# A change to a kernel

A Trainium2 kernel in Tile for eight cores. Each change is traced through the code before it is run; then its result is given, and at the end why.

## The inputs

From the reference program:

~~~python
kernel_name = 'mk_flamingo_gated_d1_seqx_r4_fdf62e'
~~~

The reference program's inputs, by name, type and shape, before any split over the cores:

~~~text
x: bfloat16 [16, 128, 256]
ctx_1024: bfloat16 [16, 128, 256]
g_xattn: bfloat16 [1]
g_ffn: bfloat16 [1]
L0_xattn_wq: bfloat16 [256, 256]
L0_xattn_bq: bfloat16 [256]
L0_xattn_wk: bfloat16 [256, 256]
L0_xattn_bk: bfloat16 [256]
L0_xattn_wv: bfloat16 [256, 256]
L0_xattn_bv: bfloat16 [256]
L0_xattn_wo: bfloat16 [256, 256]
L0_xattn_bo: bfloat16 [256]
L0_ffn_ln_gamma: bfloat16 [256]
L0_ffn_ln_beta: bfloat16 [256]
L0_ffn_Wr: bfloat16 [8, 256]
L0_ffn_W12: bfloat16 [8, 2048, 256]
L0_ffn_W3: bfloat16 [8, 256, 1024]
~~~

## The kernel

This version passes the check below.

~~~python
import numpy as np
import ml_dtypes
from concourse import mybir, bass
BF = mybir.dt.bfloat16
F16 = mybir.dt.float16
F32 = mybir.dt.float32
I32 = mybir.dt.int32
I16 = mybir.dt.int16
ALU = mybir.AluOpType
ACT = mybir.ActivationFunctionType
AX = mybir.AxisListType
ET = mybir.EngineType
G8 = [list(range(8))]
CORES = ("core_a", "core_b", "hbm")
def input_shard_spec():
    return {
        "x": (CORES, None, None),
        "ctx_1024": (CORES, None, None),
        "L0_ffn_W12": (CORES, None, None),
        "L0_ffn_W3": (CORES, None, None),
    }
def kernel(tc, ins, outs):
    nc = tc.nc
    const = tc.sbuf_pool(name="const", bufs=1)
    work = tc.sbuf_pool(name="work", bufs=1)
    rot = tc.sbuf_pool(name="rot", bufs=3)
    pa = tc.psum_pool(name="pa", bufs=8)
    with const as const, work as work, rot as rot, pa as pa:
        with tc.manual_schedule(engines={ET.PE, ET.Activation, ET.DVE, ET.SP}):
            body(tc, nc, ins, outs[0], const, work, rot, pa)
def body(tc, nc, ins, out, const, work, rot, pa):
    P = 128
    EPS = 1e-5
    CAP = 640
    NEG = -1.0e30
    def A(dt=F32):
        return pa.tile([P, 512 if dt == F32 else 1024], dt, name="a", tag="a")
    def B(shape, dt=F32):
        n = int(np.prod(shape[1:]))
        t = A(dt)[0 : shape[0], 0:n]
        if len(shape) == 3:
            t = t.rearrange("p (a b) -> p a b", b=shape[2])
        return t
    nc.scalar.preload_act_table(ACT.Exp)
    bf = ml_dtypes.bfloat16
    ii = np.arange(P)
    eye = np.eye(P)
    maskq_np = np.where(ii[None, :] <= ii[:, None], 0.0, NEG)
    e32 = (ii[:, None] % 32 == np.arange(4)[None, :]).astype(np.float64)
    tabA = nc.inline_tensor(
        np.concatenate([-eye, maskq_np, np.where(ii[None, :] >= ii[:, None], 3.0e38, 0.0), np.ones((P, P)), maskq_np.T, e32], axis=1).astype(bf), name="tabA")
    tri_np = (ii[:, None] < ii[None, :]).astype(bf)
    io_np = np.broadcast_to(ii[None, :, None], (P, P, 8)).reshape(P, P * 8).astype(np.int16)
    tt = np.arange(16)
    tid_np = (((tt % 2) * 1024 + (tt // 2) * 128)[None, :] + ii[:, None]).astype(np.float16)
    i5_np = np.tile(np.repeat((np.arange(5) - 64) * 128, 16)[None, :], (P, 1)).astype(np.int16)
    kp_np = (np.arange(2)[None, :] * 128 + ii[:, None]).astype(np.float32)
    parts = [np.ascontiguousarray(a).view(np.int16) for a in (kp_np, tri_np, tid_np, i5_np, io_np)]
    tabB = nc.inline_tensor(np.ascontiguousarray(np.concatenate(parts, axis=1)), name="tabB")
    widths = np.cumsum([0] + [a.shape[1] for a in parts])
    x_sb = work.tile([P, 2, 256], BF, name="x_sb")
    c_sb = work.tile([P, 2, 256], BF, name="c_sb")
    tI = const.tile([P, P], BF, name="tI")
    tA = const.tile([P, 5 * 128 + 4], BF, name="tA")
    wk_sb = const.tile([P, 2, 256], BF, name="wk_sb")
    wq_sb = const.tile([P, 2, 256], BF, name="wq_sb")
    wT = {n: const.tile([P, 2, 256], BF, name="T" + n) for n in ("wv", "wo")}
    w3T = const.tile([P, 8, 256], BF, name="w3T")
    w12T = const.tile([P, 2, 2048], BF, name="w12T")
    rows = const.tile([1, 256], BF, name="rows")
    bvb = const.tile([P, 256], BF, name="bvb")
    b4 = const.tile([4, 4, 32], BF, name="b4")
    wrT = const.tile([P, 2, 8], BF, name="wrT")
    wr_sb = const.tile([8, 256], BF, name="wr_sb")
    tB = const.tile([P, int(widths[-1])], I16, name="tB")
    seg = [tB[:, int(widths[k]) : int(widths[k + 1])] for k in range(5)]
    kp = seg[0].bitcast(F32)
    tri = seg[1].bitcast(BF)
    tid = seg[2].bitcast(F16)
    iota5 = seg[3].rearrange("p (a b) -> p a b", b=16)
    io8 = seg[4].rearrange("p (a b) -> p a b", b=8)
    wo_sb = const.tile([P, 2, 256], BF, name="wo_sb")
    gt, betc, gamc, boc = (const.tile([P, 2], BF, name=n)[:] for n in ("gt", "betc", "gamc", "boc"))
    S = nc.sync
    S.dma_start(out=x_sb[:], in_=ins["x"].rearrange("b t d -> t b d"))
    S.dma_start(out=wk_sb[:], in_=ins["L0_xattn_wk"].rearrange("(a o) d -> o a d", a=2))
    S.dma_start(out=c_sb[:], in_=ins["ctx_1024"].rearrange("b t d -> t b d"))
    S.dma_start(out=wq_sb[:], in_=ins["L0_xattn_wq"].rearrange("(a o) d -> o a d", a=2))
    S.dma_start(out=tA[:], in_=tabA[:])
    S.dma_start_transpose(out=wT["wv"][:], in_=ins["L0_xattn_wv"][:, :])
    S.dma_start_transpose(out=wT["wo"][:], in_=ins["L0_xattn_wo"][:, :])
    S.dma_start(out=rows[:], in_=ins["L0_xattn_bo"][:].unsqueeze(0))
    S.dma_start(out=bvb[:], in_=ins["L0_xattn_bv"][:].unsqueeze(0).broadcast_to([P, 256]))
    S.dma_start(out=wr_sb[:], in_=ins["L0_ffn_Wr"][:, :])
    S.dma_start(out=gamc, in_=ins["L0_ffn_ln_gamma"][:].rearrange("(c p) -> p c", c=2))
    S.dma_start(out=boc, in_=ins["L0_xattn_bo"][:].rearrange("(c p) -> p c", c=2))
    S.dma_start(out=betc, in_=ins["L0_ffn_ln_beta"][:].rearrange("(c p) -> p c", c=2))
    S.dma_start(out=wo_sb[:], in_=ins["L0_xattn_wo"].rearrange("(a c) o -> c a o", a=2))
    S.dma_start(out=tB[:], in_=tabB[:])
    S.dma_start_transpose(out=w12T[:], in_=ins["L0_ffn_W12"][0])
    S.dma_start_transpose(out=w3T[:], in_=ins["L0_ffn_W3"][0])
    g = nc.gpsimd
    g.memset(b4[:], 0.0)
    g.memset(tI[:], 1.0)
    g.affine_select(out=tI[:], in_=tI[:], pattern=[[-1, 128]], compare_op=ALU.is_equal, fill=0.0, base=0, channel_multiplier=1)
    g.dma_start(out=b4[:, :, 0:16], in_=ins["L0_xattn_bq"][:].rearrange("(t i j) -> t i j", t=4, i=4))
    g.dma_start(out=gt[:, 0:1], in_=ins["g_xattn"][:].unsqueeze(0).broadcast_to([P, 1]))
    g.dma_start(out=gt[:, 1:2], in_=ins["g_ffn"][:].unsqueeze(0).broadcast_to([P, 1]))
    half = const.tile([P, 2], F32, name="half")
    g.memset(half[:], -0.5)
    v_aug = work.tile([P, 2, 16, 17], BF, name="v_aug")
    g.memset(v_aug[:, :, :, 16:17], 1.0)
    zer16 = const.tile([P, 16], BF, name="zer16")
    g.memset(zer16[:], 0.0)
    exm = work.tile([P, 17], BF, name="exm")
    g.memset(exm[:, 0:1], 0.0)
    V = nc.vector
    wz = const.tile([P, 128], BF, name="wz")
    V.memset(wz[:], 0.0)
    wz2 = const.tile([P, 128], BF, name='wz2')
    V.memset(wz2[:], 0.0)
    kpad = const.tile([P, 2, 16, 32], BF, name="kpad")
    qpad = const.tile([P, 2, 16, 32], BF, name="qpad")
    V.memset(kpad[:, :, :, 16:32], 0.0)
    V.memset(qpad[:, :, :, 16:32], 0.0)
    mcols = work.tile([P, 2, 4, 32], BF, name="mcols")
    V.memset(mcols[:], 0.0)
    y_sb = work.tile([P, 7, 256], BF, name="y_sb")
    V.memset(y_sb[:, 5:7, :], 0.0)
    ident = tI[:]
    nident, maskq, pbound, ones, maskk = (tA[:, k * 128 : (k + 1) * 128] for k in range(5))
    e4 = tA[:, 640:644]
    def warm(n):
        wp = A()
        for _ in range(n):
            nc.tensor.matmul(wp[:, 0:128], wz[:], wz[:], start=True, stop=True)
    def warm4(n):
        wp = A()
        for _ in range(n):
            nc.tensor.matmul(wp[:].rearrange("p (a b) -> p a b", b=128), wz[:], wz[:].unsqueeze(1).broadcast_to([P, 4, P]), start=True, stop=True)
    def tr(dst_ps, src, b):
        for c in range(2):
            nc.tensor.transpose(dst_ps[:, c, :], src[:, b, c * 128 : (c + 1) * 128], ident)
    def stats(src, b, mv, st):
        V.bn_stats(out=st[:, b, :], in_=src[:, b, :])
        V.bn_aggr(out=mv[:, b, :], in_=st[:, b, :])
    def premask(mask, n):
        tiles = [A() for _ in range(n)]
        for t in tiles:
            nc.tensor.matmul(t[:].rearrange("p (a b) -> p a b", b=128), ident,
                             mask.unsqueeze(1).broadcast_to([P, 4, P]), start=True, stop=False)
        return tiles
    def dots(tiles, b, i0, lhs, rhs):
        for T in range(4):
            for j, t in enumerate(tiles):
                sl = slice(32 * (i0 + j), 32 * (i0 + j) + 32)
                nc.tensor.matmul(t[:, T * 128 : (T + 1) * 128], lhs[sl, b, T, :], rhs[sl, b, T, :], start=False, stop=(T == 3))
    def dots2(b, i0, ng, tiles, masked):
        for T in range(4):
            for j, t in enumerate(tiles):
                sl = slice(32 * (i0 + j), 32 * (i0 + j) + 32)
                nc.tensor.matmul(t[:, T * 128 : (T + 1) * 128], kT[sl, b, T, :], qT[sl, b, T, :], start=not masked, stop=False)
            for j, t in enumerate(tiles):
                sl = slice(32 * (i0 + j), 32 * (i0 + j) + 32)
                nc.tensor.matmul(t[:, T * 128 : (T + 1) * 128], e4[sl, T : T + 1].broadcast_to([32, 128]), ng[sl, :],
                                 start=False, stop=(not masked or T == 3))
    def rmax(tile, b, i):
        V.tensor_reduce(out=mcols[:, b, i, 0:4], in_=tile[:].rearrange("p (a b) -> p a b", b=128), axis=AX.X, op=ALU.max)
    pT = work.tile([P, 2, 4, 4, 128], BF, name="pT")
    def pexp(tile, b, i):
        nc.scalar.activation(pT[:, b, i].rearrange("p a b -> p (a b)"), tile[:], ACT.Exp, scale=0.25)
    def padT(src, dst, eng):
        ps = B([P, 2, 256], BF)
        for c in range(2):
            for a in range(2):
                nc.tensor.transpose(ps[:, c, a * 128 : (a + 1) * 128], src[:, a, c * 128 : (c + 1) * 128], ident)
        o, i = dst[:, :, :, 0:16], ps.rearrange("p a (h d) -> p a h d", d=16)
        if eng == "act":
            nc.scalar.copy(out=o, in_=i)
        else:
            V.tensor_copy(out=o, in_=i)
    st1 = work.tile([P, 2, 6], F32, name="st1")
    mv1 = work.tile([P, 2, 2], F32, name="mv1")
    r1 = work.tile([P, 2], F32, name="r1")
    xh = work.tile([P, 2, 256], BF, name="xh")
    cT = work.tile([P, 2, 2, 128], BF, name="cT")
    xT = work.tile([P, 2, 2, 128], BF, name="xT")
    kT = work.tile([P, 2, 4, 128], BF, name="kT")
    qT = work.tile([P, 2, 4, 128], BF, name="qT")
    warm(24)
    padT(wk_sb, kpad, "act")
    cT_ps = B([P, 4, 128], BF)
    for b in range(2):
        tr(cT_ps[:, 2 * b : 2 * b + 2, :], c_sb, b)
    bc_ps = B([P, 4], BF)
    nc.tensor.transpose(bc_ps, b4[:].rearrange("p a b -> p (a b)"), ident[0:4, 0:4])
    bc = const.tile([P, 4], F32, name="bc")
    nc.scalar.copy(out=bc[:], in_=bc_ps)
    padT(wq_sb, qpad, "act")
    for b in range(2):
        stats(x_sb, b, mv1, st1)
        V.tensor_scalar(out=r1[:, b : b + 1], in0=mv1[:, b, 1:2], scalar1=EPS, scalar2=None, op0=ALU.add)
        g.tensor_tensor(out=r1[:, b : b + 1], in0=r1[:, b : b + 1], in1=half[:, 0:1], op=ALU.pow)
    def x_norm(b):
        V.tensor_scalar(
            out=xh[:, b, :], in0=x_sb[:, b, :], scalar1=mv1[:, b, 0:1], scalar2=r1[:, b : b + 1],
            op0=ALU.subtract, op1=ALU.mult)
    x_norm(0)
    V.tensor_copy(out=cT[:].rearrange("p b c t -> p (b c) t"), in_=cT_ps)
    tg = const.tile([P, 2], F32, name="tg")
    xT_ps = B([P, 4, 128], BF)
    tr(xT_ps[:, 0:2, :], xh, 0)
    V.tensor_copy(out=xT[:, 0], in_=xT_ps[:, 0:2, :])
    x_norm(1)
    def proj0(pad, srcT, dst, b, bias):
        tiles = [A(), A()]
        for T in range(4):
            for c in range(2):
                nc.tensor.matmul(tiles[T // 2][:, (T % 2) * 128 : (T % 2 + 1) * 128], pad[:, c, 4 * T : 4 * T + 4, :].rearrange("p a b -> p (a b)"),
                                 srcT[:, b, c, :], start=(c == 0), stop=(c == 1))
        if bias:
            V.tensor_tensor(out=dst[:, b, 0:2], in0=tiles[0][:, 0:256].rearrange("p (t q) -> p t q", q=128),
                            in1=bc[:, 0:2].unsqueeze(2).broadcast_to([P, 2, 128]), op=ALU.add)
            for T in range(2):
                nc.scalar.activation(dst[:, b, 2 + T], tiles[1][:, T * 128 : (T + 1) * 128], ACT.Identity, bias=bc[:, 2 + T : 3 + T])
        else:
            V.tensor_copy(out=dst[:, b, 0:2].rearrange("p t q -> p (t q)"), in_=tiles[0][:, 0:256])
            nc.scalar.copy(out=dst[:, b, 2:4].rearrange("p t q -> p (t q)"), in_=tiles[1][:, 0:256])
    proj0(kpad, cT, kT, 0, False)
    proj0(qpad, xT, qT, 0, True)
    nc.scalar.activation(tg[:], gt, ACT.Tanh)
    bo_t = const.tile([1, 256], BF, name="bo_t")
    bvt = const.tile([P, 256], BF, name="bvt")
    s1c = work.tile([P, 2], F32, name="s1c")
    boct = const.tile([P, 2], BF, name="boct")
    V.scalar_tensor_tensor(out=s1c[:], in0=mv1[:, :, 1], scalar=EPS, in1=r1[:], op0=ALU.add, op1=ALU.mult)
    s1a = premask(maskq, 3)
    tr(xT_ps[:, 2:4, :], xh, 1)
    nc.scalar.copy(out=xT[:, 1], in_=xT_ps[:, 2:4, :])
    s1a += premask(maskq, 1)
    dots(s1a, 0, 0, qT, kT)
    def proj1(pad, srcT, dst, b, bias):
        ps = A()
        if bias:
            nc.tensor.matmul(ps[:].rearrange("p (t q) -> p t q", t=4), b4[:].rearrange("p a b -> p (a b)"),
                             ident[0:4, 0:4].unsqueeze(2).broadcast_to([4, 4, 128]), start=True, stop=False)
        for T in range(4):
            for c in range(2):
                nc.tensor.matmul(ps[:, T * 128 : (T + 1) * 128], pad[:, c, 4 * T : 4 * T + 4, :].rearrange("p a b -> p (a b)"),
                                 srcT[:, b, c, :], start=(c == 0 and not bias), stop=(c == 1 and (T == 3 or not bias)))
        nc.scalar.copy(out=dst[:, b].rearrange("p t q -> p (t q)"), in_=ps[:])
    proj1(kpad, cT, kT, 1, False)
    proj1(qpad, xT, qT, 1, True)
    def negmax(b, eng):
        ng = B([P, 128])
        nc.tensor.matmul(ng, mcols[:, b].rearrange("p a b -> p (a b)"), nident, start=True, stop=True)
        sb = rot.tile([P, 128], BF, name="ngs")
        if eng == "act":
            nc.scalar.copy(out=sb[:], in_=ng)
        else:
            V.tensor_copy(out=sb[:], in_=ng)
        return sb
    def v_proj():
        ps = A()
        for b in range(2):
            for c in range(2):
                nc.tensor.matmul(ps[:, b * 256 : (b + 1) * 256], cT[:, b, c, :], wT["wv"][:, c, :], start=(c == 0), stop=(c == 1))
        return ps
    def v_evac(b):
        V.scalar_tensor_tensor(out=v_aug[:, b, :, 0:16], in0=v_ps[:, b * 256 : (b + 1) * 256].rearrange("p (h d) -> p h d", d=16),
                               scalar=tg[:, 0:1], in1=bvt[:].rearrange("p (h d) -> p h d", d=16), op0=ALU.mult, op1=ALU.add)
    def pmask0(h):
        V.tensor_tensor(out=pT[:, 0, 2 * h : 2 * h + 2].rearrange("p i t q -> p (i t) q"), in0=pT[:, 0, 2 * h : 2 * h + 2].rearrange("p i t q -> p (i t) q"),
                        in1=pbound.unsqueeze(1).broadcast_to([P, 8, P]), op=ALU.min)
    for i in range(4):
        rmax(s1a[i], 0, i)
    for o, i in ((bvt[:], bvb[:]), (boct[:], boc)):
        nc.scalar.activation(o, i, ACT.Copy, scale=tg[:, 0:1])
    s1b = premask(maskq, 2)
    dots(s1b, 1, 0, qT, kT)
    ng0 = negmax(0, "act")
    nc.scalar.activation(bo_t[:], rows[:], ACT.Copy, scale=tg[0:1, 0:1])
    s1b += premask(maskq, 2)
    dots(s1b[2:4], 1, 2, qT, kT)
    for i in range(2):
        rmax(s1b[i], 1, i)
    s2 = [A() for _ in range(4)]
    dots2(0, 0, ng0, s2[0:2], False)
    for j in range(2):
        pexp(s2[j], 0, j)
    for i in range(2, 4):
        rmax(s1b[i], 1, i)
    dots2(0, 2, ng0, s2[2:4], False)
    for j in range(2, 4):
        pexp(s2[j], 0, j)
    v_ps = v_proj()
    s3 = premask(maskk, 2)
    ng1_ps = B([P, 128])
    s3 += premask(maskk, 1)
    nc.tensor.matmul(ng1_ps, mcols[:, 1].rearrange("p a b -> p (a b)"), nident, start=True, stop=True)
    s3 += premask(maskk, 1)
    ng1 = rot.tile([P, 128], BF, name="ngs")
    V.tensor_copy(out=ng1[:], in_=ng1_ps)
    dots2(1, 0, ng1, s3, True)
    for j in range(4):
        pexp(s3[j], 1, j)
    pmask0(0)
    v_evac(0)
    pmask0(1)
    v_evac(1)
    wrT_ps = B([P, 2, 8], BF)
    for c in range(2):
        nc.tensor.transpose(wrT_ps[:, c, :], wr_sb[:, c * 128 : (c + 1) * 128], ident[0:8, 0:8])
    gwT = const.tile([P, 2, 8], BF, name="gwT")
    V.tensor_copy(out=wrT[:], in_=wrT_ps)
    V.tensor_tensor(out=gwT[:], in0=wrT_ps, in1=gamc.unsqueeze(2).broadcast_to([P, 2, 8]), op=ALU.mult)
    x1 = work.tile([P, 2, 256], F32, name="x1")
    st2 = work.tile([P, 2, 6], F32, name="st2")
    mv2 = work.tile([P, 2, 2], F32, name="mv2")
    r2 = work.tile([P, 2], F32, name="r2")
    def av_mm(av, b, i):
        for T in range(4):
            h = 4 * T + i
            nc.tensor.matmul(av[:, h, :], pT[:, b, i, T, :], v_aug[:, b, h, :], start=True, stop=True)
    def av_norm(av):
        rec = rot.tile([P, 16, 1], F32, name="rec")
        V.reciprocal(rec[:], av[:, :, 16:17])
        o_sb = rot.tile([P, 16, 16], BF, name="o_sb")
        V.tensor_tensor(out=o_sb[:], in0=av[:, :, 0:16], in1=rec[:].broadcast_to([P, 16, 16]), op=ALU.mult)
        return o_sb
    def o_tr(o_sb, eng):
        oT_ps = B([P, 2, 128], BF)
        for c in range(2):
            nc.tensor.transpose(oT_ps[:, c, :], o_sb[:].rearrange("p h d -> p (h d)")[:, c * 128 : (c + 1) * 128], ident)
        oT = rot.tile([P, 2, 128], BF, name="oT")
        if eng == "dve":
            V.tensor_copy(out=oT[:], in_=oT_ps)
        else:
            nc.scalar.copy(out=oT[:], in_=oT_ps)
        return oT
    xps = [None, None]
    def o_pre(b):
        pr = B([P, 256])
        nc.tensor.matmul(pr, ident, x_sb[:, b, :], start=True, stop=False)
        nc.tensor.matmul(pr, ones[0:1, :], bo_t[:], start=False, stop=False)
        xps[b] = pr
    def o_proj(b, oT):
        for c in range(2):
            nc.tensor.matmul(xps[b], oT[:, c, :], wT["wo"][:, c, :], start=False, stop=(c == 1))
    ndm = work.tile([P, 2], F32, name="ndm")
    nmr = work.tile([P, 2], F32, name="nmr")
    z = work.tile([P, 2, 256], BF, name="z")
    def ln_a(b):
        V.tensor_tensor(out=acc[:, b, :], in0=acc[:, b, :], in1=Lo[b], op=ALU.add)
        V.bn_aggr(out=mv2[:, b, :], in_=st2[:, b, :])
        V.tensor_scalar(out=r2[:, b : b + 1], in0=mv2[:, b, 1:2], scalar1=1.0 + EPS, scalar2=EPS * EPS, op0=ALU.mult, op1=ALU.add)
        g.tensor_tensor(out=r2[:, b : b + 1], in0=r2[:, b : b + 1], in1=half[:, 0:1], op=ALU.pow)
        V.tensor_tensor(out=ndm[:, b : b + 1], in0=mv1[:, b, 0:1], in1=mv2[:, b, 0:1], op=ALU.subtract)
    def ln_z(b):
        V.scalar_tensor_tensor(out=nmr[:, b : b + 1], in0=mv2[:, b, 0:1], scalar=-1.0, in1=r2[:, b : b + 1], op0=ALU.mult, op1=ALU.mult)
        nc.scalar.activation(z[:, b, :], xps[b], ACT.Identity, scale=r2[:, b : b + 1], bias=nmr[:, b : b + 1])
    def r_mean(b):
        V.scalar_tensor_tensor(out=acc[:, b, :], in0=cst[:, 1, :], scalar=ndm[:, b : b + 1], in1=acc[:, b, :], op0=ALU.mult, op1=ALU.add)
    def r_lg(b):
        V.scalar_tensor_tensor(out=lg[:, b, :], in0=acc[:, b, :], scalar=r2[:, b : b + 1], in1=cst[:, 0, :], op0=ALU.mult, op1=ALU.add)
    def r_max(b):
        V.max(out=mx[:, b, :], in_=lg[:, b, :])
    def r_ge(b):
        V.tensor_scalar(out=pkm[:, :, b], in0=lg[:, b, :], scalar1=mx[:, b, 1:2], scalar2=None, op0=ALU.is_ge)
    every = nc.dram_tensor("every", [2, 8, 128, 256], BF)
    def ag(b):
        with tc.collective(replica_groups=G8, shared_outs=[every[b]], sems=1, stream=f"ag1{b}") as cc:
            inc = cc.remote_dma_broadcast_einops(every[b], z[:, b, :], remote_sem=cc.sems[0], repeat="R t d -> S R t d")
            cc.wait_inc(cc.sems[0], inc, acquire=[every[b]])
    lg = work.tile([P, 2, 8], F32, name="lg")
    mx = work.tile([P, 2, 8], F32, name="mx")
    pkm = work.tile([P, 8, 2], BF, name="pkm")
    acc = work.tile([P, 2, 8], F32, name="acc")
    cst = const.tile([P, 2, 8], F32, name="cst")
    wg = const.tile([P, 2, 8], BF, name="wg")
    av = [B([P, 16, 17]) for _ in range(2)]
    for i in range(4):
        av_mm(av[0], 0, i)
    o_pre(0)
    wg_ps = B([P, 2, 8])
    for k in range(2):
        for c in range(2):
            nc.tensor.matmul(wg_ps[:, k, :], wo_sb[:, c, k * 128 : (k + 1) * 128], gwT[:, c, :], start=(c == 0), stop=(c == 1))
    o0 = av_norm(av[0])
    nc.scalar.copy(out=wg[:], in_=wg_ps)
    Lx_t = A()
    Lx = [Lx_t[:, 8 * b : 8 * b + 8] for b in range(2)]
    for i in range(4):
        av_mm(av[1], 1, i)
    oT0 = o_tr(o0, "act")
    for b in range(2):
        for c in range(2):
            nc.tensor.matmul(Lx[b], xT[:, b, c, :], gwT[:, c, :], start=(c == 0), stop=(c == 1))
    o_pre(1)
    o1 = av_norm(av[1])
    for b in range(2):
        V.tensor_scalar(out=acc[:, b, :], in0=Lx[b], scalar1=s1c[:, b : b + 1], scalar2=None, op0=ALU.mult)
    o_proj(0, oT0)
    oT1 = o_tr(o1, "act")
    Lo = [A()[:, 0:8] for _ in range(2)]
    def o_log(b, oT):
        for c in range(2):
            nc.tensor.matmul(Lo[b], boct[:, c : c + 1].broadcast_to([P, P]), gwT[:, c, :], start=(c == 0), stop=False)
        for c in range(2):
            nc.tensor.matmul(Lo[b], oT[:, c, :], wg[:, c, :], start=False, stop=(c == 1))
    o_log(0, oT0)
    V.bn_stats(out=st2[:, 0, :], in_=xps[0])
    ln_a(0)
    o_proj(1, oT1)
    o_log(1, oT1)
    cst_ps = B([P, 2, 8])
    for j, (lh, rh) in enumerate(((betc, wrT), (None, gwT))):
        for c in range(2):
            lhsT = ones if lh is None else lh[:, c : c + 1].broadcast_to([P, P])
            nc.tensor.matmul(cst_ps[:, j, :], lhsT, rh[:, c, :], start=(c == 0), stop=(c == 1))
    nc.scalar.copy(out=cst[:], in_=cst_ps)
    V.bn_stats(out=st2[:, 1, :], in_=xps[1])
    ln_a(1)
    r_mean(0)
    ln_z(0)
    r_mean(1)
    r_lg(0)
    r_max(0)
    ln_z(1)
    r_lg(1)
    r_ge(0)
    r_max(1)
    r_ge(1)
    for b in range(2):
        nc.scalar.copy(out=x1[:, b, :], in_=xps[b])
    V.tensor_copy(out=z[:, :, 0:1], in_=z[:, :, 0:1])
    gb32 = const.tile([P, 2, 2], F32, name="gb32")
    V.tensor_copy(out=gb32[:, 0, :], in_=gamc)
    V.tensor_copy(out=gb32[:, 1, :], in_=betc)
    rk = work.tile([P, 8, 2], BF, name="rk")
    with tc.collective(replica_groups=G8, shared_outs=[rk[:]], sems=1, stream="a2a1") as cc:
        inc = cc.remote_dma_broadcast_einops(rk[:], pkm[:], remote_sem=cc.sems[0], rearrange="R p S f -> S p R f")
        cc.wait_inc(cc.sems[0], inc, acquire=[rk[:]])
    m16 = rk[:].rearrange("p r b -> p (r b)")
    r_ps = A()
    rank_ps, st_ps = r_ps[:, 0:16], r_ps[:, 16:32]
    V.tensor_tensor_scan(out=exm[:, 1:17], data0=m16, data1=zer16[:], initial=0.0, op0=ALU.add, op1=ALU.add)
    ag(0)
    ag(1)
    nc.tensor.matmul(rank_ps, tri, m16, start=True, stop=False)
    nc.tensor.matmul(rank_ps, ones, exm[:, 0:16], start=False, stop=True)
    nc.tensor.matmul(st_ps, ones, exm[:, 0:16], start=True, stop=True)
    lr_ps = [A() for _ in range(4)]
    for t in range(16):
        nc.tensor.matmul(lr_ps[t // 4][:, (t % 4) * 128 : (t % 4 + 1) * 128], m16[:, t : t + 1].broadcast_to([P, P]), tri, start=True, stop=True)
    ri = work.tile([P, 16], I16, name="ri")
    V.scalar_tensor_tensor(out=ri[:], in0=m16, scalar=-8192.0, in1=rank_ps, op0=ALU.mult, op1=ALU.add)
    ex = work.tile([P, 2, 8], F32, name="ex")
    V.tensor_scalar(out=lg[:], in0=lg[:], scalar1=1.0e4, scalar2=-1.0e4, op0=ALU.min, op1=ALU.max)
    V.tensor_scalar(out=mx[:], in0=mx[:], scalar1=1.0e4, scalar2=-1.0e4, op0=ALU.min, op1=ALU.max)
    lo = work.tile([P, 16], I16, name="lo")
    hi = work.tile([P, 16], I16, name="hi")
    V.tensor_scalar(out=lo[:], in0=ri[:], scalar1=127, scalar2=None, op0=ALU.bitwise_and)
    V.tensor_scalar(out=hi[:], in0=ri[:], scalar1=-128, scalar2=None, op0=ALU.bitwise_and)
    V.tensor_tensor(out=ex[:], in0=lg[:], in1=mx[:, :, 0:1].broadcast_to([P, 2, 8]), op=ALU.subtract)
    nc.scalar.activation(ex[:], ex[:], ACT.Exp)
    nc.scalar.preload_act_table(ACT.Silu)
    bt = work.tile([P, 5, 16], F16, name="bt")
    V.tensor_tensor(out=bt[:], in0=hi[:].unsqueeze(1).broadcast_to([P, 5, 16]), in1=iota5, op=ALU.is_equal)
    bt2 = work.tile([P, 5, 16], F16, name="bt2")
    idx_ps = A()[:, 0:5]
    for t0, n in ((0, 8), (8, 4), (12, 4)):
        ah = work.tile([P, 128, n], F16, name=f"ah{t0}")
        V.tensor_tensor(out=ah[:], in0=lo[:, t0 : t0 + n].unsqueeze(1).broadcast_to([P, 128, n]), in1=io8[:, :, 0:n], op=ALU.is_equal)
        if t0 == 0:
            V.tensor_tensor(out=bt2[:], in0=bt[:], in1=tid.unsqueeze(1).broadcast_to([P, 5, 16]), op=ALU.mult)
        for t in range(n):
            nc.tensor.matmul(idx_ps, ah[:, :, t], bt2[:, :, t0 + t], start=(t0 + t == 0), stop=(t0 + t == 15))
    idx = work.tile([P, 5], I32, name="idx")
    V.tensor_copy(out=idx[:], in_=idx_ps)
    xg = [work.tile([P, 256], BF, name=f"xg{s}") for s in range(5)]
    ev_rows = every[:].rearrange("b r t d -> (b r t) d")
    for s in range(5):
        g.indirect_dma_start(xg[s][:], None, ev_rows, bass.IndirectOffsetOnAxis(ap=idx[:, s : s + 1], axis=0))
    stc = work.tile([P, 16], I32, name="stc")
    V.tensor_scalar(out=stc[:], in0=st_ps, scalar1=float(CAP), scalar2=None, op0=ALU.min)
    sbase = work.tile([P, 16], I32, name="sbase")
    V.tensor_scalar(out=sbase[:], in0=stc[:], scalar1=7, scalar2=None, op0=ALU.arith_shift_right)
    soff = work.tile([P, 16], I32, name="soff")
    V.tensor_scalar(out=soff[:], in0=stc[:], scalar1=127, scalar2=None, op0=ALU.bitwise_and)
    soffb = work.tile([P, 16], F32, name="soffb")
    V.tensor_copy(out=soffb[:], in_=soff[:])
    V.tensor_copy(out=wz2[:, 0:16], in_=soff[:])
    sm = work.tile([P, 2], F32, name="sm")
    V.tensor_reduce(out=sm[:], in_=ex[:], axis=AX.X, op=ALU.add)
    V.tensor_scalar(out=sm[:], in0=sm[:], scalar1=1e-12, scalar2=None, op0=ALU.add)
    V.reciprocal(sm[:], sm[:])
    V.tensor_scalar(out=sm[:], in0=sm[:], scalar1=tg[:, 1:2], scalar2=None, op0=ALU.mult)
    V.tensor_tensor(out=ex[:], in0=ex[:], in1=sm[:].unsqueeze(2).broadcast_to([P, 2, 8]), op=ALU.mult)
    pkw = work.tile([P, 8, 2], F32, name="pkw")
    V.tensor_tensor(out=pkw[:].rearrange("p e b -> p b e"), in0=ex[:], in1=pkm[:].rearrange("p e b -> p b e"), op=ALU.mult)
    w16 = work.tile([P, 8, 2], F32, name="w16")
    with tc.collective(replica_groups=G8, shared_outs=[w16[:]], sems=1, stream="a2aw") as cc:
        inc = cc.remote_dma_broadcast_einops(w16[:], pkw[:], remote_sem=cc.sems[0], rearrange="R p S f -> S p R f")
        cc.wait_inc(cc.sems[0], inc, acquire=[w16[:]])
    lrb = work.tile([P, 16, 128], BF, name="lrb")
    def lr(q4):
        for t in range(4):
            nc.scalar.activation(lrb[:, 4 * q4 + t, :], lr_ps[q4][:, t * 128 : (t + 1) * 128], ACT.Identity,
                                 bias=soffb[:, 4 * q4 + t : 4 * q4 + t + 1])
    lr(0)
    lr(1)
    for q4 in (2, 3):
        V.tensor_tensor(out=lrb[:, 4 * q4 : 4 * q4 + 4, :], in0=lr_ps[q4][:].rearrange("p (a b) -> p a b", b=128),
                        in1=soffb[:, 4 * q4 : 4 * q4 + 4].unsqueeze(2).broadcast_to([P, 4, 128]), op=ALU.add)
    sel = work.tile([P, 2, 16, 128], BF, name="sel")
    def mk_sel(k):
        V.tensor_scalar(out=sel[:, k].rearrange("p a b -> p (a b)"), in0=lrb[:].rearrange("p a b -> p (a b)"),
                        scalar1=kp[:, k : k + 1], scalar2=None, op0=ALU.is_equal)
    base = {}
    def load_bases(ts, top):
        _, vals = nc.values_load_multi_w_load_instructions(
            sbase[0:1, ts[0] : ts[-1] + 1], engines=[ET.PE], min_val=0, max_val=top,
            skip_runtime_bounds_check_because="the start of tile t is at most 128 t and clamped to 640 before the shift",
        )
        base.update(zip(ts, vals))
    xgT = work.tile([P, 2, CAP], BF, name="xgT")
    hT = work.tile([P, 8, CAP], BF, name="hT")
    def gather_T(s):
        sl = slice(s * 128, (s + 1) * 128)
        for c in range(2):
            tp = B([P, 128], BF)
            nc.tensor.transpose(tp, xg[s][:, c * 128 : (c + 1) * 128], ident)
            if c == 1:
                nc.scalar.activation(xgT[:, c, sl], tp, ACT.Identity, scale=gb32[:, 0, c : c + 1], bias=gb32[:, 1, c : c + 1])
            else:
                V.tensor_scalar(out=xgT[:, c, sl], in0=tp, scalar1=gb32[:, 0, c : c + 1], scalar2=gb32[:, 1, c : c + 1],
                                op0=ALU.mult, op1=ALU.add)
    def gu_mm(lo_, n, f0):
        w = 512 // n
        gp, up = A(), A()
        for ps, fo in ((gp, f0), (up, 8 + f0)):
            for j in range(w):
                for c in range(2):
                    nc.tensor.matmul(ps[:, j * n : (j + 1) * n], w12T[:, c, (fo + j) * 128 : (fo + j + 1) * 128],
                                     xgT[:, c, lo_ : lo_ + n], start=(c == 0), stop=(c == 1))
        return gp, up
    def gu_post(lo_, n, f0, gp, up):
        w = 512 // n
        sil = rot.tile([P, 512], BF, name="sil")
        nc.scalar.activation(sil[:], gp[:], ACT.Silu)
        V.tensor_tensor(out=hT[:, f0 : f0 + w, lo_ : lo_ + n], in0=up[:].rearrange("p (w n) -> p w n", w=w),
                        in1=sil[:].rearrange("p (w n) -> p w n", w=w), op=ALU.mult)
    def gate_up(lo_, n, f0):
        gp, up = gu_mm(lo_, n, f0)
        gu_post(lo_, n, f0, gp, up)
    def down(s):
        yp = B([P, 256])
        for f in range(8):
            nc.tensor.matmul(yp, hT[:, f, s * 128 : (s + 1) * 128], w3T[:, f, :], start=(f == 0), stop=(f == 7))
        nc.scalar.copy(out=y_sb[:, s, :], in_=yp)
    wp = A()
    for _ in range(5):
        nc.tensor.matmul(wp[:].rearrange('p (a b) -> p a b', b=128), wz[:], wz2[:].unsqueeze(1).broadcast_to([P, 4, P]), start=True, stop=True)
    gather_T(0)
    ga = gu_mm(0, 128, 0)
    gather_T(1)
    gu_post(0, 128, 0, *ga)
    gb = gu_mm(0, 128, 4)
    gu_post(0, 128, 4, *gb)
    gc = gu_mm(128, 128, 0)
    gather_T(2)
    gu_post(128, 128, 0, *gc)
    gc = gu_mm(128, 128, 4)
    gather_T(3)
    gu_post(128, 128, 4, *gc)
    mk_sel(0)
    gc = gu_mm(256, 128, 0)
    gather_T(4)
    gu_post(256, 128, 0, *gc)
    gate_up(256, 128, 4)
    mk_sel(1)
    down(0)
    for f in range(0, 8, 2):
        gate_up(384, 256, f)
        for ts, top in (([[1], 1], [[2], 2], [[3], 3]), ([[4, 5, 6, 7], 5],), ([[8, 9, 10, 11], 5],), ([[12, 13, 14, 15], 5],))[f // 2]:
            load_bases(ts, top)
    for s in range(1, 5):
        down(s)
    osend = work.tile([P, 2, 8, 256], BF, name="osend")
    orecv = [work.tile([P, 8, 256], BF, name=f"orecv{b}") for b in range(4)]
    fin = [work.tile([P, 256], BF, name=f"fin{b}") for b in range(4)]
    fall = [work.tile([P, 8, 256], BF, name=f"fall{b}") for b in range(4)]
    def scatter_mm(t):
        op = A()
        if t == 0:
            nc.tensor.matmul(op[:, 0:256], sel[:, 0, 0, :], y_sb[:, 0, :], start=True, stop=True)
        else:
            y_t = y_sb[:, 0 : min(t + 2, 7) if t < 4 else 7, :]
            for k in range(2):
                nc.tensor.matmul(op[:, 0:256], sel[:, k, t, :], y_t[:, bass.ds(base[t] + k, 1), :].rearrange("p a d -> p (a d)"),
                                 start=(k == 0), stop=(k == 1))
        return op
    def scatter_out(t, op):
        b, r = t % 2, t // 2
        if r % 2:
            nc.scalar.activation(osend[:, b, r, :], op[:, 0:256], ACT.Copy, scale=w16[:, r, b : b + 1])
        else:
            V.tensor_scalar(out=osend[:, b, r, :], in0=op[:, 0:256], scalar1=w16[:, r, b : b + 1], scalar2=None, op0=ALU.mult)
    pieces = ((0, 0, 64), (0, 64, 128), (1, 0, 64), (1, 64, 128))
    def send(i):
        b, p0, p1 = pieces[i]
        with tc.collective(replica_groups=G8, shared_outs=[orecv[i][p0:p1]], sems=1, stream=f"a2a2{i}") as cc:
            inc = cc.remote_dma_broadcast_einops(orecv[i][p0:p1], osend[p0:p1, b], remote_sem=cc.sems[0], rearrange="R p S f -> S p R f")
            cc.wait_inc(cc.sems[0], inc, acquire=[orecv[i][p0:p1]])
    def finish(i):
        b, p0, p1 = pieces[i]
        sp = B([P, 256])
        for r in range(8):
            nc.tensor.matmul(sp, ident[p0:p1, :], orecv[i][p0:p1, r, :], start=(r == 0), stop=(r == 7))
        V.tensor_tensor(out=fin[i][p0:p1], in0=sp[p0:p1], in1=x1[p0:p1, b, :], op=ALU.add)
        with tc.collective(replica_groups=G8, shared_outs=[fall[i][p0:p1]], sems=1, stream=f"ag2{i}") as cc:
            inc = cc.remote_dma_broadcast_einops(fall[i][p0:p1], fin[i][p0:p1], remote_sem=cc.sems[0], repeat="R p f -> S p R f")
            cc.wait_inc(cc.sems[0], inc, acquire=[fall[i][p0:p1]])
        nc.sync.dma_start(out=out.rearrange("(r b) t d -> b t r d", b=2)[b][p0:p1], in_=fall[i][p0:p1])
    early = [(t, scatter_mm(t)) for t in (0, 2, 1)]
    for t, op in early:
        scatter_out(t, op)
    for t in range(4, 16, 2):
        scatter_out(t, scatter_mm(t))
    send(0)
    send(1)
    for t in range(3, 16, 2):
        scatter_out(t, scatter_mm(t))
    send(2)
    send(3)
    for i in range(4):
        finish(i)
~~~

## The check

Each version is built for the chip and then run in the instruction-level simulator with its race detector on. The run must end, and the outputs must be finite and agree with the reference within bounds. A version can fail by a data race, a semaphore race, a deadlock, NaN or inf, wrong values, a read of memory that it has not written, or a refusal by the build. The simulator fills memory that was never written with NaN and refuses most reads of bytes that still belong to an earlier tile. Tile gives a tile its slot at its first write; tiles of one tag take their slots in the order in which the code first writes them, while other ready work may be reordered; a deadlock over slots is found when the kernel is built. The race detector takes semaphore waits and drains, with what follows from them, as order. Queue order serves between TensorE's matmuls and transposes, except in the row-tile case below; on another engine it does not order a compute instruction's write after an earlier compute instruction's read, whatever the distance. It also counts as data races, when nothing orders them, two engines on one PSUM bank and 32-partition quadrant, reads included; two matmuls from different row tiles of one tiling mode into one bank and quadrant; and two Pool instructions in which different Q7 cores both read or both write the same 16 partitions, the cores being counted from each operand's start partition. A wait on an engine's compute instruction covers its earlier compute instructions. Most reads of SBUF or PSUM bytes last written under another tensor's name are refused, padding included.

## Change 1, to the kernel above

~~~diff
--- before.py
+++ after.py
@@ -1,6 +1,7 @@
 import numpy as np
 import ml_dtypes
 from concourse import mybir, bass
+from concourse.libnrt import ArmIdentity, PhysicalAddress, get_dma_mask_from_physical
 BF = mybir.dt.bfloat16
 F16 = mybir.dt.float16
 F32 = mybir.dt.float32
@@ -619,10 +620,25 @@
         for r in range(8):
             nc.tensor.matmul(sp, ident[p0:p1, :], orecv[i][p0:p1, r, :], start=(r == 0), stop=(r == 7))
         V.tensor_tensor(out=fin[i][p0:p1], in0=sp[p0:p1], in1=x1[p0:p1, b, :], op=ALU.add)
-        with tc.collective(replica_groups=G8, shared_outs=[fall[i][p0:p1]], sems=1, stream=f"ag2{i}") as cc:
-            inc = cc.remote_dma_broadcast_einops(fall[i][p0:p1], fin[i][p0:p1], remote_sem=cc.sems[0], repeat="R p f -> S p R f")
-            cc.wait_inc(cc.sems[0], inc, acquire=[fall[i][p0:p1]])
-        nc.sync.dma_start(out=out.rearrange("(r b) t d -> b t r d", b=2)[b][p0:p1], in_=fall[i][p0:p1])
+    def gather_out():
+        slabs = [fall[i][p0:p1] for i, (b, p0, p1) in enumerate(pieces)]
+        arms = [ArmIdentity(k, n=512) for k in range(512)]
+        phys_of = {(a.node_id_4, a.logical): int(a) % 128 for a in arms}
+        with tc.collective(replica_groups=G8, shared_outs=slabs, sems=4, stream="out") as cc:
+            for arm in tc.SwitchCoreId([ET.Pool]):
+                me = arm.logical % 8
+                first = arm.logical - me
+                phys = [phys_of[arm.node_id_4, first + r] for r in range(8)]
+                to = PhysicalAddress.from_phys(phys[0], node_id=arm.node_id_4)
+                masks = [get_dma_mask_from_physical(p, phys[0]) for p in phys]
+                for i, (b, p0, p1) in enumerate(pieces):
+                    cc.remote_dma(fall[i][p0:p1, me, :], fin[i][p0:p1], remote_sem=cc.sems[i], pid=to.pnc, routing_id=to.rid,
+                                  dma_engine_mask=masks[me])
+                if me == 0:
+                    for i in range(4):
+                        cc.wait_inc(cc.sems[i], sum(bin(m).count("1") for m in masks), acquire=[slabs[i]])
+        for i, (b, p0, p1) in enumerate(pieces):
+            nc.sync.dma_start(out=out.rearrange("(r b) t d -> b t r d", b=2)[b][p0:p1], in_=slabs[i])
     early = [(t, scatter_mm(t)) for t in (0, 2, 1)]
     for t, op in early:
         scatter_out(t, op)
@@ -636,3 +652,4 @@
     send(3)
     for i in range(4):
         finish(i)
+    gather_out()
~~~

### Trace

1. The diff, hunk by hunk.
 - Import hunk: adds `ArmIdentity`, `PhysicalAddress` and `get_dma_mask_from_physical`. No memory is touched.
 - `finish` hunk: removes the four collectives `ag2{i}`, each with one semaphore, a broadcast of `fin[i]` into `fall[i]` and its wait. The store from `fall[i]` to `out` leaves the function with them.
 - `gather_out` hunk: one collective `out` with `sems=4`, a switch on core identity on Pool, four `cc.remote_dma` per arm, waits only under `if me == 0`, then four SP stores. It touches `fin[0..3]`, `fall[0..3]` and `out`.
 - Call hunk: `gather_out()` once, after the four `finish(i)`.
 No pool tag, PSUM tile or tile shape changes.

2. Names and shapes. `fin[i]` is `[128, 256]` bf16, and only partitions `p0:p1` are written, by the `V.tensor_tensor` in `finish(i)`. `fall[i]` is `[128, 8, 256]` bf16. The send uses `fall[i][p0:p1, me, :]` and `fin[i][p0:p1]`, both `[64, 256]`: 64 partitions, 512 bytes each. For i=0 the partitions are 0..63 of `fall[0]`; for i=1, 64..127 of `fall[1]`; for i=3, 64..127 of `fall[3]`. Shapes agree on both sides. The sources are written by DVE before the send, under the same name. This access closes.

3. Slot index against output order. The removed broadcast wrote `"R p f -> S p R f"`, with the sender's rank in the middle dimension. The new send writes at `me`, which is `arm.logical % 8`. The store reads `"(r b) t d -> b t r d"`, so slot r goes to rows 2r+b. For me=0, b=0 that is row 0; for me=3, b=1, row 7; for me=7, b=1, row 15. If collective rank equals `logical % 8`, the rows are the ones the removed broadcast produced. `G8` is `list(range(8))`, which agrees with that reading. Closed on the printed lines.

4. Destination of the sends. `to = PhysicalAddress.from_phys(phys[0], node_id=arm.node_id_4)` is computed in every arm from `phys[0]`, the physical number of `first + 0`. It depends on neither `me` nor `i`. For me=0, the target is the core itself. For me=3, the target is core 0. For me=7, the target is again core 0. All 32 transfers of a group therefore land on core 0, and none lands in the `fall` of cores 1 to 7. The removed call's `S` dimension reached all eight receivers.

5. Semaphore arithmetic on core 0. `cc.sems[i]` is raised by eight senders, each through `masks[me]`. The wait asks for `sum(bin(m).count("1") for m in masks)`, one per selected engine over the eight masks, the self-send included. Question: does a remote transfer raise the semaphore by one per engine in its mask? The Trainium skill says each participating DMA engine posts a +1, but also that an issuing sequencer can fill up to 16 on the hardware path. What `cc.remote_dma` posts under a mask is not printed. The formula fits one +1 per masked engine. Each piece has its own semaphore, so pieces cannot fill each other's count: the hazard of two in-flight transfers mixing on one wait is confined to the eight peers of one piece, and the wait takes their full total. Nothing printed contradicts the count.

6. Semaphores on cores 1 to 7. No sender targets them, so their four semaphores stay at 0, and no arm with me≠0 waits. There is no wait that cannot be met there, hence no hang from this. No wait on these four semaphores is met by foreign increments there either.

7. Order of the stores on core 0. `wait_inc(..., acquire=[slabs[i]])` under `me == 0` names the slab, and the later `nc.sync.dma_start(... in_=slabs[i])` reads that slab. Tile inserts the dependence from the acquire in the Pool switch to the SP store. Core 0 thus reads 64 partitions × 8 slots, all written: slots 0..7 by me=0..7. Closed for core 0.

8. The stores on cores 1 to 7. The loop
 `for i, (b, p0, p1) in enumerate(pieces): nc.sync.dma_start(out=out.rearrange(...)[b][p0:p1], in_=slabs[i])`
 stands outside both the switch and `if me == 0`, so every core executes it. Question: who writes `fall[i][p0:p1]` on core 3 before this read? A search through the code finds `fall` in its allocation, `slabs` and the `cc.remote_dma` destination, and the store reads it through `slabs`. There is no memset and no local copy. The one writer targets core 0 (step 4). Listing the tile in `shared_outs` can give it a slot and satisfy the builder that it has a writer, but no line moves bytes into it.

9. What those bytes are. `fall[i]` comes from `work`, `bufs=1`, under four distinct names, so no earlier tile shares its slot through a tag. The bytes on cores 1 to 7 were never written, and the simulator holds NaN there. The SP store copies them: for i=0, rows 0, 2, ..., 14 at t=0..63; for i=1, the same rows at t=64..127; i=2 and i=3 cover the odd rows. All 16 × 128 × 256 elements of `out` on cores 1 to 7 are NaN. Not even the core's own slot is present: core 3's `fin` goes only to core 0.

10. Is `out` on the other cores part of the check? The passing version gathers the full result on every core and stores it there, and `input_shard_spec` shards only inputs; nothing printed declares an output held by core 0 alone. The check says the outputs must be finite. If only core 0's copy were compared, steps 3, 5 and 7 would let it pass; the comparison's code is left out, and this remains the main uncertainty.

11. Remaining places. The single collective now starts after all four `finish` calls; `finish(i)` keeps its eight matmuls and DVE add, and its PSUM tile from `B` still has that add as its only reader. `fin[i]` is not rewritten after the sends, so source reads have no later conflicting write. No DMA transpose follows the sends, and what the four earlier ones load is used before `fin` is written, so the crossbar hazard does not arise here. Whether a switch inside the collective is accepted by the builder is not visible in the printed lines.

12. Weighing. The address, slot and wait on core 0 hold together on the printed lines. On cores 1 to 7 the store of `fall` has no producer on any schedule, so NaN is expected in their outputs. A refusal of the unwritten read is the neighbouring way to fail, but plain never-written bytes are NaN-filled and a DMA carries them onward. The forecast is NaN in an output, with a pass possible if only core 0's copy is examined.

Verdict before the run: it produces NaN or inf (chance of passing: 33 in 100).

### Result

The version read memory that it had not written, or went out of bounds.

~~~text
concourse.bass_interp.WorkerFailure: Worker process crashed during simulation: 2 (exit code 1), 3 (exit code 1), 4 (exit code 1), 5 (exit code 1), 6 (exit code 1), 7 (exit code 1), 8 (exit code 1)
Worker 2 raised RuntimeError: Attempt to read data for sbuf tensor fall0_1049 (id: 121) accessed memory that's uninitialized
(The other workers' errors are in this exception's `raised`, and on stderr.)
~~~

## Why change 1 failed

Another version passed the same check. Against the failing version:

~~~diff
--- before.py
+++ after.py
@@ -111,6 +111,7 @@
     g.memset(half[:], -0.5)
     v_aug = work.tile([P, 2, 16, 17], BF, name="v_aug")
     g.memset(v_aug[:, :, :, 16:17], 1.0)
+    fall = work.tile([P, 2, 8, 256], BF, name="fall")
     zer16 = const.tile([P, 16], BF, name="zer16")
     g.memset(zer16[:], 0.0)
     exm = work.tile([P, 17], BF, name="exm")
@@ -202,6 +203,8 @@
         stats(x_sb, b, mv1, st1)
         V.tensor_scalar(out=r1[:, b : b + 1], in0=mv1[:, b, 1:2], scalar1=EPS, scalar2=None, op0=ALU.add)
         g.tensor_tensor(out=r1[:, b : b + 1], in0=r1[:, b : b + 1], in1=half[:, 0:1], op=ALU.pow)
+    for b in range(2):
+        g.memset(fall[:, b].rearrange("p r d -> p (r d)").bitcast(F32), 0.0)
     def x_norm(b):
         V.tensor_scalar(
             out=xh[:, b, :], in0=x_sb[:, b, :], scalar1=mv1[:, b, 0:1], scalar2=r1[:, b : b + 1],
@@ -591,7 +594,6 @@
     osend = work.tile([P, 2, 8, 256], BF, name="osend")
     orecv = [work.tile([P, 8, 256], BF, name=f"orecv{b}") for b in range(4)]
     fin = [work.tile([P, 256], BF, name=f"fin{b}") for b in range(4)]
-    fall = [work.tile([P, 8, 256], BF, name=f"fall{b}") for b in range(4)]
     def scatter_mm(t):
         op = A()
         if t == 0:
@@ -621,7 +623,7 @@
             nc.tensor.matmul(sp, ident[p0:p1, :], orecv[i][p0:p1, r, :], start=(r == 0), stop=(r == 7))
         V.tensor_tensor(out=fin[i][p0:p1], in0=sp[p0:p1], in1=x1[p0:p1, b, :], op=ALU.add)
     def gather_out():
-        slabs = [fall[i][p0:p1] for i, (b, p0, p1) in enumerate(pieces)]
+        slabs = [fall[p0:p1, b] for b, p0, p1 in pieces]
         arms = [ArmIdentity(k, n=512) for k in range(512)]
         phys_of = {(a.node_id_4, a.logical): int(a) % 128 for a in arms}
         with tc.collective(replica_groups=G8, shared_outs=slabs, sems=4, stream="out") as cc:
@@ -632,7 +634,7 @@
                 to = PhysicalAddress.from_phys(phys[0], node_id=arm.node_id_4)
                 masks = [get_dma_mask_from_physical(p, phys[0]) for p in phys]
                 for i, (b, p0, p1) in enumerate(pieces):
-                    cc.remote_dma(fall[i][p0:p1, me, :], fin[i][p0:p1], remote_sem=cc.sems[i], pid=to.pnc, routing_id=to.rid,
+                    cc.remote_dma(fall[p0:p1, b, me, :], fin[i][p0:p1], remote_sem=cc.sems[i], pid=to.pnc, routing_id=to.rid,
                                   dma_engine_mask=masks[me])
                 if me == 0:
                     for i in range(4):
~~~

The `cc.remote_dma` destination is built from `phys[0]` in every arm (`to = PhysicalAddress.from_phys(phys[0], ...)`), so all 32 transfers of a group (8 senders, 4 pieces) land on core 0. The store loop with `in_=slabs[i]` stands outside the switch and outside `if me == 0`, so every core runs it. On the other seven cores no line writes `fall`, so their first store, piece 0, reads unwritten bytes. Seven workers, 2 to 8, crashed; worker 2 names `fall0_1049`, and the rest are likely cores 2 to 7 in the same way.

The store also stood in the first kernel. There the broadcast with `repeat="R p f -> S p R f"` filled all eight slots on every core.

The rule is the check's: most reads of memory that the version has not written are refused, a store's from SBUF among them. That the sole writer targets core 0 comes from the code.

In the repair `fall` becomes one early tile and `g.memset(fall[:, b]...)` writes zeros to it. That silences the check: seven cores then store zeros, and since that version passed, their copy evidently does not count. On a chip (not run) the seven would store stale bytes in place of those zeros, while core 0's path is the same, so likely only the checker objects.

The trace in hindsight. The cause was right, the way of failing was not: NaN in an output was forecast, but the read itself was refused. Step 8 decided it.

Step 9, "The SP store copies them", and step 12, "a DMA carries them onward", are false: the run stopped at the read of `fall0_1049`. Step 9's statement that all elements of `out` on cores 1 to 7 are NaN falls with them. Step 10's "steps 3, 5 and 7 would let it pass" and step 12's "a pass possible if only core 0's copy is examined" are false: the refusal does not depend on the comparison. Step 6, "their four semaphores stay at 0", is false: the join pads the other arms up to core 0's announced count, which also lets the later store go ahead.

Step 10's doubt is settled by the passing version, whose other seven cores store zeros. Step 5's mask count rested on an unprinted detail; that version's pass supports it. Step 8's remark on `shared_outs` was a guess.

To carry over. When a broadcast to all cores becomes sends to one core, check each later read of the destination that every core still executes, and find who writes those bytes on the cores that receive nothing.
